# A change to a kernel

A Trainium2 kernel in raw Bass. Each change is traced through the code before it is run; then its result is given, and at the end why.

## The inputs

From the reference program:

~~~python
kernel_name = 'mk_adj_preln_d4_adj_r2_58a23c'
~~~

The reference program's inputs, by name, type and shape:

~~~text
x: float32 [8, 2048, 64]
adj: int32 [2048, 2048]
L0_gnn_W: float32 [64, 64]
L0_gnn_a: float32 [128, 1]
L0_gnn_gamma: float32 [2048]
L0_gnn_beta: float32 [2048]
L1_gnn_Wh: float32 [4, 64, 64]
L1_gnn_bh: float32 [4, 64]
L1_gnn_Wo: float32 [64, 256]
L1_gnn_bo: float32 [64]
L1_gnn_gamma: float32 [64]
L1_gnn_beta: float32 [64]
L2_gnn_weight: float32 [64, 64]
L2_gnn_query: float32 [64, 64]
L2_gnn_key_p: float32 [64, 64]
L3_gnn_W: float32 [64, 64]
L3_gnn_a: float32 [128, 1]
~~~

## The kernel

This version passes the check below. Parts that the changes do not touch are left out, as marked.

~~~python
import concourse.bass as bass
from concourse import mybir
from contextlib import ExitStack
F32 = mybir.dt.float32
F16 = mybir.dt.float16
I32 = mybir.dt.int32
ALU = mybir.AluOpType
ACT = mybir.ActivationFunctionType
AX = mybir.AxisListType
P = 128
B, N, D = 8, 2048, 64
NT = N // P
E = B * D
# ... lines 14 to 16 left out
DK = float(N) ** 0.5
NL = 16
RW = D + 2
# ... lines 20 to 22 left out
SLOTS = [BY_RANK[PLACE_OF.index(t)] for t in range(NT)]
NU = 5
UNITS = [dict(heads=1, w=RW, slope=0.2, factor=1.0 / DK, add=True),
# ... lines 26 to 28 left out
         dict(heads=1, w=RW, slope=0.2, factor=1.0, add=True)]
NRB = 4
LATE = 3
ROWBUF = [max(SLOTS[i::NRB]) * RW * B for i in range(NRB)]
# ... lines 33 to 35 left out
NSC = 3
NHR = 4
NPS = 4
JOB_AT = [0, NT, NT * (HEADS + 1), NT * (HEADS + 2), NT * (HEADS + 3)]
def job(u, t, h=0):
    return JOB_AT[u] + UNITS[u]["heads"] * t + h
def chunks(t):
    K = SLOTS[t]
    n = -(-K // CHUNK)
    return [(K * c // n, K * (c + 1) // n - K * c // n) for c in range(n)]
def act_part(u, n):
    return max(1, n // 4) if UNITS[u]["add"] else n // 3 if u in (1, 2) else n // 2
# ... lines 48 to 50 left out
def count_chunks():
    act = 0
    for u, un in enumerate(UNITS):
        for t in range(NT):
            if un["add"]:
                act += 1
            else:
                for h in range(un["heads"]):
                    for c, (_, n) in enumerate(chunks(t)):
                        CHUNK_OF[u, t, h, c] = len(CHUNK_OF)
                        act += act_part(u, n) > 0
# ... lines 62 to 77 left out
FAR_UNITS = ([dict(layer=0, keys=0, values=0, own=0, w=RW, slope=0.2, factor=1.0 / DK, add=True)]
             + [dict(layer=1, keys=h, values=h, own=h, w=D, slope=None, factor=1.0, add=False)
                for h in range(HEADS)]
             + [dict(layer=1, keys=H2, values=H2, own=None, w=D, slope=None, factor=1.0, add=False)]
             + [dict(layer=2, keys=0, values=1, own=2, w=D, slope=0.01, factor=1.0, add=False)]
             + [dict(layer=3, keys=0, values=0, own=0, w=RW, slope=0.2, factor=1.0, add=True)])
PROJ = [(1, RW), (HEADS, D), (3, D), (1, RW)]
# ... lines 85 to 89 left out
    return 16 * len(range(slot, 4 * NT * (layer + 1), NST))
def far_steps(u):
# ... lines 92 to 104 stand in the diff
    tabs = [nc.dram_tensor(f"tab{l}", (PROJ[l][0] * N, B * PROJ[l][1]), F32, kind="Internal").ap() for l in range(4)]
    h1_rows = nc.dram_tensor("h1_rows", (N, E), F32, kind="Internal").ap()
# ... lines 107 to 109 left out
    tables = [tabs[0], h1_rows, h2_table, h3_rows, tabs[3]]
    owns = [None] + [nc.dram_tensor(f"own{u}", (N, E if u < 4 else B * RW), F32, kind="Internal").ap()
                     for u in range(1, NU)]
    ctx = ExitStack()
    with ctx:
        def sb(name, shape, dt=F32):
            return ctx.enter_context(nc.sbuf_tensor(name, shape, dt))
        def sem(name):
            return ctx.enter_context(nc.semaphore(name))
# ... lines 119 to 122 left out
            def take(width):
                at[0] += width
                assert at[0] <= big_w, at[0]
                return big[:, at[0] - width:at[0]]
            return take
        X = big[:, 0:NT * E].rearrange("p (t e) -> p t e", t=NT)
        take = taker(NT * E)
# ... lines 130 to 141 left out
        nstage = take(NPS * 4 * RW).rearrange("p (s e) -> p s e", s=NPS)
# ... lines 143 to 152 left out
        take = taker(NT * E)
        adjt = take(3 * N).bitcast(I32).rearrange("p (s n) -> p s n", s=3)
        masks = [take(N // 2).bitcast(F16) for _ in range(4)]\
            + [beyond[:, i * N // 2:(i + 1) * N // 2].bitcast(F16) for i in range(2)]
# ... lines 157 to 163 stand in the diff
        classes, classi = take(NV), take(NV).bitcast(I32)
        wload = take(16 * D)
        lists = take(NT * NL).rearrange("p (t k) -> p t k", t=NT)
        ones = take(P)
# ... lines 168 to 176 left out
        take = taker(NT * E)
        far_H = take(NT * E).rearrange("p (t e) -> p t e", t=NT)
        far_out = take(NT * E).rearrange("p (t e) -> p t e", t=NT)
        far_rows = [take(NT * RW) for _ in range(3)]
# ... lines 181 to 190 left out
        WB = [sb("WB0", [P, 1, 2, RW]), sb("WB1", [P, HEADS, 2, D]), sb("WB2", [P, 3, 2, D]),
              sb("WB3", [P, 1, 2, RW])]
# ... lines 193 to 217 left out
        def bank(i, n=1):
            return PS[:, i * 512:(i + n) * 512]
# ... lines 220 to 224 left out
        BACK_BANK = 3
# ... lines 226 to 233 left out
        w_in = sem("w_in")
        iota_made = sem("iota_made")
# ... lines 236 to 242 stand in the diff
        rank_summed = sem("rank_summed")
        rank_taken = sem("rank_taken")
# ... lines 245 to 277 left out
        half_stored = [sem(f"half_stored{i}") for i in range(NPS)]
        pair_scattered = [sem(f"pair_scattered{i}") for i in range(2)]
        half_projected = sem("half_projected")
        half_staged = sem("half_staged")
# ... lines 282 to 357 left out
        def over_d(ap, n):
            return ap.unsqueeze(2).to_broadcast([P, n, D])
        def feature(r):
            return rows64[:, r, :].unsqueeze(1).to_broadcast([P, B, D])
        def width(u):
            return UNITS[u]["w"] * B
        def rows_of(u, t):
            return rowbuf[t % NRB][:, 0:SLOTS[t] * width(u)].rearrange("p (k e) -> p k e", e=width(u))
        def scores(u, t):
            nh, K = UNITS[u]["heads"], SLOTS[t]
            return sc[:, t % NSC, 0:nh * K * B].rearrange("p (h k b) -> p h k b", h=nh, k=K)
# ... lines 369 to 373 left out
        def rows_free(engine, g):
            if g >= NRB:
                u, t = divmod(g - NRB, NT)
                if UNITS[u]["add"]:
# ... lines 378 to 381 left out
        def rows_written(pool, u):
            if u == 0:
                for i in range(NPS):
                    pool.wait_ge(half_stored[i], 16 * (2 * NT // NPS))
# ... lines 386 to 391 left out
        def own_written(sp, u):
            if u == 4:
                for i in range(NPS):
                    sp.wait_ge(half_stored[i], 16 * (2 * NT // NPS) * 2)
# ... lines 396 to 407 left out
        def table_far(u, tab):
            if tab == H2:
                return h2_table
            return tabs[FAR_UNITS[u]["layer"]][tab * N:(tab + 1) * N, :]
# ... lines 412 to 414 left out
        def load_far(sp, u):
# ... lines 416 to 418 left out
            with sp.Fori(0, B) as b:
                sp.wait_ge(far_summed, NT * (B * u + b) + 1)
                for to, tab in zip(far_rows, (un["keys"], un["values"], queries)):
                    rows = table_far(u, tab).rearrange("(t p) (b c) -> p t b c", p=P, b=B)
                    sp.dma_start(to[:, 0:NT * w].rearrange("p (t c) -> p t c", t=NT).unsqueeze(2),
# ... lines 424 to 428 left out
        def load_weights(engine, i):
# ... lines 430 to 435 left out
                             L1_Wo.rearrange("o (h d) -> o h d", h=HEADS)).then_inc(w_in, 16)
            engine.dma_start(wload[D:P, (8 + i) * D:(9 + i) * D], L3_W).then_inc(w_in, 16)
            engine.dma_start(turned_w[0:HEADS, 2, i * D:(i + 1) * D], L1_bh).then_inc(w_in, 16)
        @block.sync
        def _(sp):
            def load_vectors():
                sp.dma_start(turned_w[0:NT, 0, :], L0_gamma.rearrange("(t p) -> t p", p=P)).then_inc(w_in, 16)
                sp.dma_start(turned_w[0:NT, 1, :], L0_beta.rearrange("(t p) -> t p", p=P)).then_inc(w_in, 16)
                sp.dma_start(abc[:, 0, :], L0_a.rearrange("a o -> (a o)").partition_broadcast(P)).then_inc(w_in, 16)
                sp.dma_start(abc[:, 1, :], L3_a.rearrange("a o -> (a o)").partition_broadcast(P)).then_inc(w_in, 16)
                for i, v in enumerate([L1_bo, L1_gamma, L1_beta]):
                    sp.dma_start(rows64[:, i, :], v.partition_broadcast(P)).then_inc(w_in, 16)
            for c in range(NT):
# ... lines 449 to 457 stand in the diff
                                 x[:, t * P:(t + 1) * P, :].rearrange("b n d -> n b d")).then_inc(x_in[t // 2], 16)
            def store_halves(l, t):
                if 0 <= t < NT:
                    for q in range(2):
                        m = 2 * (NT * (l // 3) + t) + q
                        to = tabs[0] if l == 0 else owns[4]
                        sp.wait_ge(half_staged, m + 1)
                        sp.dma_start(to[t * P:(t + 1) * P, q * 4 * RW:(q + 1) * 4 * RW], nstage[:, m % NPS, :])\
                          .then_inc(half_stored[m % NPS], 16)
            for t in range(NT):
                store_halves(0, t)
            by_place = xs.rearrange("(t p) e -> p t e", p=P)
            sp.wait_ge(scattered, 16 * NT)
            sp.dma_start(SI[:, :, :], by_place[:, :, 2 * E:]).then_inc(info_loaded, 16)
            def near():
                def load_self(u, t):
                    if 0 <= t < NT:
                        rows_free(sp, NT * u + t)
                        sp.dma_start(rowbuf[t % NRB][:, 0:width(u)], owns[u][t * P:(t + 1) * P, :])\
                          .then_inc(self_loaded[t % NRB], 16)
                def store_h(l, t):
                    if 0 <= t < NT:
                        k = NT * (0, 0, 2)[l] + t
                        sp.wait_ge(h_made, NT * (l - 1) + t + 1)
                        sp.dma_start(owns[2 * l - 1][t * P:(t + 1) * P, :], hring[:, k % NHR, :])\
                          .then_inc(hrow_stored[k % NHR], 16)
                def store_h2(t):
                    if 0 <= t < NT:
                        sp.wait_ge(h2_out, t + 1)
                        sp.dma_start(owns[2][t * P:(t + 1) * P, :], hring[:, (NT + t) % NHR, :])\
                          .then_inc(hrow_stored[(NT + t) % NHR], 16)
                def load_rows(i):
                    for j, to in enumerate((X, H0)):
                        sp.dma_start(to[:, 4 * i:4 * i + 4, :], by_place[:, 4 * i:4 * i + 4, j * E:(j + 1) * E])\
# ... lines 492 to 497 left out
                for u in range(NU):
# ... lines 499 to 508 left out
                    else:
                        for m in range(NT + 10):
# ... lines 511 to 516 left out
                            if u == 3:
                                store_halves(3, m - 6)
# ... lines 519 to 522 left out
            def far_away():
                def store(layer, t):
                    ng, w = PROJ[layer]
                    for q in range(4):
                        m = 4 * (NT * layer + t) + q
                        to = tabs[layer][0:ng * N, :].rearrange("(g t p) e -> t p g e", g=ng, p=P)
                        sp.wait_ge(staged, m + 1)
                        sp.dma_start(to[t, :, :, 2 * q * w:2 * (q + 1) * w],
# ... lines 531 to 533 left out
                for i in range(NPS):
                    sp.wait_ge(half_stored[i], 16 * (2 * NT // NPS))
                for t in range(NT):
                    sp.dma_start(X[:, t, :].rearrange("p (b d) -> p b d", b=B),
# ... lines 538 to 553 left out
                for b in range(B):
                    sp.dma_start(out[b, :, :].rearrange("(t p) d -> p t d", p=P),
                                 X[:, 0:NT, b * D:(b + 1) * D]).then_inc(out_stored, 16)
# ... lines 557 to 564 left out
        def _(pool):
            pool.memset(ident[:, :], 0.0).then_inc(ident_made, 1)
            pool.memset(ones[:, :], 1.0).then_inc(ident_made, 1)
# ... lines 568 to 571 left out
            pool.iota(classi, pattern=[[-1, NV]], base=NV - 1, channel_multiplier=0).then_inc(iota_made, 1)
# ... lines 573 to 576 left out
            pool.memset(averaging[D:P, D:P], 1.0 / D).then_inc(consts_made, 1)
            pool.wait_ge(ident_made, 3)
            pool.wait_ge(consts_made, 3)
# ... lines 580 to 589 stand in the diff
                                   pattern=[[1, P if q == 4 else E]], channel_multiplier=-1).then_inc(triangle_made, 1)
            for c in range(NT):
# ... lines 592 to 595 left out
                pool.tensor_tensor(own_bits[:, c, :], mine, ident[:, :], ALU.mult).then_inc(own_found, 1)
# ... lines 597 to 605 left out
            def near():
# ... lines 607 to 621 left out
                def centre(l, t):
                    if 0 <= t < NT:
# ... lines 624 to 626 left out
                        pool.tensor_tensor(bd(norm_rows(l, t)), bd(X[:, t, :]), over_d(stats[:, 1, v], B), ALU.subtract)\
                            .then_inc(centred, 1)
                def weigh(u, t, h):
                    if 0 <= t < NT:
                        g, S, rows = NT * u + t, scores(u, t), rows_of(u, t)
# ... lines 632 to 634 left out
                        for c, (k, n) in enumerate(chunks(t)):
# ... lines 636 to 638 left out
                            n -= act_part(u, n)
                            for j in range(n):
                                ins = pool.tensor_tensor(bd(wbuf[:, i % NWB, j, :]), bd(rows[:, k + j, :]),
                                                         over_d(S[:, h, k + j, :], B), ALU.mult)
                            ins.then_inc(pool_weighed, 1)
                def finish2(m):
                    t = m - 5
                    if 0 <= t < NT:
                        pool.wait_ge(o_scaled, t + 1)
                        pool.tensor_tensor(bd(no[:, t % 4, :]), bd(no[:, t % 4, :]), feature(1), ALU.mult)\
                            .then_inc(o_affine, 1)
                def put_rows(u, t):
                    if 0 <= t < NT:
                        if u == 4:
                            at = 2 * t % NPS
                            pool.wait_ge(half_staged, 2 * (NT + t) + 2)
                            rows, to = nstage[:, at:at + 2, :].rearrange("p i e -> p (i e)"), pair_scattered[t % 2]
                        else:
                            pool.wait_ge(*((h_made, t + 1), (h2_out, t + 1), (h_made, NT + t + 1))[u - 1])
                            rows, to = hring[:, t % NHR, :], hrow_scattered[t % NHR]
                        pool.indirect_dma_start(out=tables[u], out_offset=bass.IndirectOffsetOnAxis(ap=node[:, t, :], axis=0),
                                                in_=rows, in_offset=None).then_inc(to, 16)
                def put_back(t):
                    if 0 <= t < NT:
                        pool.wait_ge(x_final, t + 1)
                        pool.indirect_dma_start(out=finished, out_offset=bass.IndirectOffsetOnAxis(ap=node[:, t, :], axis=0),
                                                in_=X[:, t, :], in_offset=None).then_inc(put_in_order, 16)
                def add_beta(t):
                    pool.wait_ge(x_added, t + 1)
                    pool.tensor_tensor(bd(X[:, t, :]), bd(X[:, t, :]), feature(2), ALU.add).then_inc(beta_added, 1)
# ... lines 669 to 704 left out
            def far_away():
                def centre(layer, t):
                    if layer < 3 and 0 <= t < NT:
                        n, v = NT * layer + t, slice(B * t, B * (t + 1))
                        pool.wait_ge(mean_made, n + 1)
                        pool.tensor_tensor(bd(far_H[:, t, :]), bd(X[:, t, :]), over_d(stats[:, 1, v], B), ALU.subtract)\
                            .then_inc(centred, 1)
                def finish(u, i):
# ... lines 713 to 724 left out
                    if u == HEADS + 1 and 3 <= i <= NT + 2:
# ... lines 726 to 728 left out
                        pool.tensor_tensor(bd(o), bd(o), over_d(ln[:, 1, (t % 2) * B:(t % 2 + 1) * B], B), ALU.mult)\
                            .then_inc(z_affine, 1)
                        pool.wait_ge(z_affine, 3 * t + 1)
                        pool.tensor_tensor(bd(o), bd(o), feature(1), ALU.mult).then_inc(z_affine, 1)
# ... lines 733 to 735 left out
                        pool.tensor_tensor(X[:, t, :], o, X[:, t, :], ALU.add).then_inc(x1_made, 1)
# ... lines 737 to 756 left out
        def _(act):
# ... lines 758 to 791 left out
            def take_turned(to):
# ... lines 793 to 795 left out
                act.activation(to, turn_bank(k), ACT.Copy).then_inc(turn_freed, 1)
            def halves(l, t, parts):
                if 0 <= t < NT:
                    for q in parts:
                        m = 2 * (NT * (l // 3) + t) + q
                        act.wait_ge(half_projected, m + 1)
                        if m >= NPS:
                            act.wait_ge(half_stored[m % NPS], 16 * (m // NPS))
# ... lines 804 to 806 left out
                        act.activation(nstage[:, m % NPS, :], b[:, 0:4 * RW], ACT.Copy).then_inc(half_staged, 1)
            def rows_step(s):
                halves(0, s - 5, (0, 1))
                t = s - 5
                if 0 <= t < NT:
                    act.wait_ge(h0_back, t + 1)
                    act.activation(XH[t][:, E:2 * E], bank(BACK_BANK), ACT.Copy).then_inc(xh_made, 1)
                if s == RANK_STEP + 1:
                    act.wait_ge(tiles_counted, 1)
                    act.activation(counts, bank(BACK_BANK), ACT.Copy).then_inc(counts_made, 1)
# ... lines 817 to 827 left out
                if 0 <= t < NT:
                    act.wait_ge(xvar_made, t + 1)
                    if t >= 4:
                        act.wait_ge(h0_made, t - 3)
                    act.activation(rT[:, t % 4, :], bank(7), ACT.Ln, bias=epsc[:, 0:1]).then_inc(xvar_logged, 1)
                    act.wait_ge(xvar_logged, t + 1)
# ... lines 834 to 840 stand in the diff
                    rows_step(s)
            for s in range(sum(len(v) for v in STEPS_WITH.values()), NT + 6):
                rows_step(s)
            def near():
# ... lines 845 to 865 left out
                def exp(u, t):
                    if 0 <= t < NT:
                        act.wait_ge(scored, NT * u + t + 1)
                        S = sc[:, t % NSC, 0:UNITS[u]["heads"] * SLOTS[t] * B]
                        act.activation(S, S, ACT.Exp).then_inc(exped, 1)
                def weigh(u, t, h):
                    if 0 <= t < NT:
                        g, S, rows = NT * u + t, scores(u, t), rows_of(u, t)
# ... lines 874 to 876 left out
                        for c, (k, n) in enumerate([(0, SLOTS[t])] if UNITS[u]["add"] else chunks(t)):
                            a = act_part(u, n)
                            if not UNITS[u]["add"] and a and CHUNK_OF[u, t, h, c] >= NWB:
                                act.wait_ge(chunk_summed, CHUNK_OF[u, t, h, c] - NWB + 1)
                            for j in range(n - a, n):
                                for b in range(B):
                                    row = rows[:, k + j, :].rearrange("p (b c) -> p b c", b=B)[:, b, 0:D]
                                    to = row if UNITS[u]["add"] else \
                                        wbuf[:, CHUNK_OF[u, t, h, c] % NWB, j, b * D:(b + 1) * D]
                                    ins = act.activation(to, row, ACT.Copy, scale=S[:, h, k + j, b:b + 1])
# ... lines 887 to 1089 left out
        def _(pe):
# ... lines 1091 to 1106 left out
                pe.matmul(pps[1 + h % 2][:, h * D:(h + 1) * D], wload[lo:lo + D, (4 + 2 * hh) * D:(6 + 2 * hh) * D],
                          wload[lo:lo + D, (4 + 2 * hh) * D:(5 + 2 * hh) * D], start=True, stop=True)
# ... lines 1109 to 1115 stand in the diff
                                   start=True, stop=True)
                mm.then_inc(tiles_counted, 1)
                pe.wait_ge(counts_made, 1)
                pe.matmul(bank(BACK_BANK), before, onehot, start=True, stop=False)
                for q in range(4):
                    mm = pe.matmul(bank(BACK_BANK), counts[:, q * P:(q + 1) * P], later[:, q, :], start=False, stop=(q == 3))
# ... lines 1122 to 1125 left out
            def turn(to, rows):
                for q in range(4):
                    mm = pe.transpose(to[:, q * P:(q + 1) * P], rows[:, q * P:(q + 1) * P], ident[:, :])
# ... lines 1129 to 1135 left out
            def half(l, t, q, hT_):
                m = 2 * (NT * (l // 3) + t) + q
                b = bank(4 + q) if l == 0 else bank(7 - 6 * q)
                if t >= 1:
                    pe.wait_ge(half_staged, m - 1)
                for i in range(2):
                    mm = pe.matmul(b[:, i * 2 * RW:(i + 1) * 2 * RW], hT_[:, (2 * q + i) * P:(2 * q + i + 1) * P],
# ... lines 1143 to 1147 left out
            for s in range(NT + 5):
# ... lines 1149 to 1164 left out
                if 0 <= t < NT:
# ... lines 1166 to 1172 left out
                    if s == RANK_STEP + 1:
                        pe.wait_ge(rank_taken, 1)
                    turn(bank(BACK_BANK), h0T[:, t % 4, :]).then_inc(h0_back, 1)
                if s == RANK_STEP:
# ... lines 1177 to 1180 left out
            pe.matmul(bank(7)[:, 0:1], ones, small[:, 15, 0:1], start=True, stop=True).then_inc(bad_summed, 1)
            def near():
                def add_up(u, t, h=0):
                    if u == 1:
                        to = bank(2 * (job(1, t, h) % 2))
                    elif UNITS[u]["add"]:
                        to = bank(t % 4)
                    else:
                        to = bank(t % 2 if u == 2 else 0)
                    if UNITS[u]["add"]:
# ... lines 1191 to 1193 left out
                        K = SLOTS[t]
                        for k in range(K):
                            mm = pe.matmul(to.rearrange("p (b d) -> p b d", b=B), ident[:, :],
                                           rows[:, k, :].rearrange("p (b c) -> p b c", b=B)[:, :, 0:D],
                                           start=(k == 0), stop=(k == K - 1))
                        mm.then_inc(summed, 1)
                    else:
                        parts = chunks(t)
                        if u == 2:
                            pe.matmul(to.rearrange("p (b d) -> p b d", b=B), ident[:, :], feature(0), start=True, stop=False)
                        for c, (_, n) in enumerate(parts):
                            i, a = CHUNK_OF[u, t, h, c], act_part(u, n)
# ... lines 1206 to 1208 left out
                            for k in range(n):
                                first, last = c == 0 and k == 0, c == len(parts) - 1 and k == n - 1
                                if u == 2:
                                    mm = pe.matmul(to, ident[:, :], wbuf[:, i % NWB, k, :], start=False, stop=last)
                                else:
                                    for q in range(4):
                                        mm = pe.matmul(to[:, q * P:(q + 1) * P], wbuf[:, i % NWB, k, q * P:(q + 1) * P],
# ... lines 1216 to 1240 left out
                pe.wait_ge(half_staged, 2 * NT)
# ... lines 1242 to 1322 left out
            def far_away():
# ... lines 1324 to 1362 left out
                def attend_far(u):
                    un = FAR_UNITS[u]
                    w, kw = un["w"], 2 if un["add"] else D
                    keys, values, queries = (r[:, 0:NT * w].rearrange("p (t c) -> p t c", t=NT) for r in far_rows)
# ... lines 1367 to 1370 left out
                    with pe.Fori(0, B) as b:
# ... lines 1372 to 1378 left out
                        with pe.Fori(0, NT) as t:
# ... lines 1380 to 1391 left out
                            for c in range(NT):
                                mm = pe.matmul(tps[0][:, 0:D], far_pT[:, c * P:(c + 1) * P], values[:, c, 0:D],
# ... lines 1394 to 1411 left out
        def _(dve):
            done = [order_done, 0]
            def run(ins):
                done[1] += 1
                ins.then_inc(done[0], 1)
                dve.wait_ge(done[0], done[1])
            def tell(ins, to, value):
                ins.then_inc(to, 1)
                dve.wait_ge(to, value)
            deg, clamped, rank, place1, place = (small[:, i, :] for i in (0, 2, 3, 4, 1))
# ... lines 1422 to 1424 left out
            run(dve.memset(epsc[:, :], EPS))
            for s in (far_summed, far_bias_made, far_scored):
# ... lines 1427 to 1433 stand in the diff
                dve.wait_ge(w_copied, 2)
                for i in range(2):
                    lo, hi = i * D, (i + 1) * D
                    for l, wb in enumerate((WB[0], WB[3])):
                        for to, half in ((D, 1), (D + 1, 0)):
                            run(dve.tensor_tensor(wtmp[lo:hi, :], wb[lo:hi, 0, i, 0:D],
                                                  abc[lo:hi, l, half * D:(half + 1) * D], ALU.mult))
                            ins = dve.tensor_reduce(wb[lo:hi, 0, i, to:to + 1], wtmp[lo:hi, :], AX.X, ALU.add)
# ... lines 1442 to 1445 left out
            def tell_classes():
                dve.wait_ge(mask_made, NT)
                run(dve.tensor_scalar(clamped, deg, float(NV - 1), None, ALU.min))
                hot = onehot.rearrange("p (v t) -> p v t", v=NV)
                tell(dve.tensor_tensor(hot, clamped.unsqueeze(1).to_broadcast([P, NV, NT]),
# ... lines 1451 to 1459 stand in the diff
                    if further:
                        run(dve.tensor_scalar(tmp, rank, float(P * r), float(P * further), ALU.is_ge, ALU.mult))
                        run(dve.tensor_tensor(place, place, tmp, ALU.add))
                tell(dve.tensor_copy(placei[:, :], place), place_made, 1)
            def find_caps():
                run(dve.memset(cap, float(BY_RANK[-1])))
                for t in range(NT - 1):
                    if BY_RANK[t] > BY_RANK[t + 1]:
                        run(dve.tensor_scalar(tmp, rank, float(P * (t + 1)), float(BY_RANK[t] - BY_RANK[t + 1]),
                                              ALU.is_lt, ALU.mult))
                        run(dve.tensor_tensor(cap, cap, tmp, ALU.add))
            def end_row(t):
# ... lines 1472 to 1474 left out
                tell(dve.scalar_tensor_tensor(h0T[:, t % 4, :], bank(C_BANK[t % 3]), 0.0, rT[:, t % 4, :], ALU.max, ALU.mult),
                     h0_made, t + 1)
            for c in range(NT):
                dve.wait_ge(own_cleared, c + 1)
                tell(dve.tensor_tensor(ranked, masks[c % len(masks)], codes, ALU.mult), mask_used, c + 1)
                for q in range(4):
                    run(dve.max(cand[:, 0, q * 8:(q + 1) * 8], ranked[:, q * (N // 4):(q + 1) * (N // 4)]))
                run(dve.max(lists[:, c, 0:8], cand[:, 0, :]))
                run(dve.match_replace(cand[:, 1, :], lists[:, c, 0:8], cand[:, 0, :], 0.0))
# ... lines 1484 to 1494 stand in the diff
                        run(dve.memset(xi[:, :, 2 + NL:3 + NL], 0.0))
                if c == RANKED_AFTER:
                    tell_classes()
                for part, (lo, hi) in enumerate(INFO_PARTS):
                    if c == hi - 1:
                        xi = XI[0] if part == 0 else XI[1][:, lo - 7:hi - 7, :]
                        run(dve.tensor_scalar(valid[:, lo:hi, :], lists[:, lo:hi, :], 0.0, None, ALU.is_gt))
                        run(dve.tensor_scalar(lists[:, lo:hi, :], lists[:, lo:hi, :], -1.0, 0.0, ALU.add, ALU.max))
                        run(dve.tensor_copy(xi[:, :, 2:2 + NL].bitcast(I32), lists[:, lo:hi, :]))
                        tell(dve.tensor_scalar(xi[:, :, 3 + NL:2 + 2 * NL], valid[:, lo:hi, 0:NL - 1], -NEG, NEG,
# ... lines 1505 to 1511 stand in the diff
            run(dve.tensor_reduce(diag, own_bits, AX.X, ALU.add))
            run(dve.tensor_reduce(nvalid, valid[:, :, :], AX.X, ALU.add))
            run(dve.tensor_tensor(bad, deg, cap, ALU.is_gt))
# ... lines 1515 to 1518 left out
            tell(dve.tensor_reduce(allbad, bad, AX.X, ALU.add), bad_made, 1)
# ... lines 1520 to 1522 left out
            def near():
                done[:] = [after_order, 0]
                dve.wait_ge(info_loaded, 16)
                def row_mean(l, s):
                    if 0 <= s < NT:
                        n, v = NT * (l - 1) + s, slice(B * s, B * (s + 1))
                        run(dve.tensor_reduce(stats[:, 0, v], bd(X[:, s, :]), AX.X, ALU.add))
                        tell(dve.tensor_scalar(stats[:, 1, v], stats[:, 0, v], 1.0 / D, None, ALU.mult), mean_made, n + 1)
                def variance(l, s):
                    if 0 <= s < NT:
                        n, v = NT * (l - 1) + s, slice(B * s, B * (s + 1))
                        dve.wait_ge(squared, n + 1)
                        tell(dve.tensor_reduce(stats[:, 2, v], bd(sqn[:, n % 2, :]), AX.X, ALU.add), var_made, n + 1)
                def end_norm(l, s):
                    if 0 <= s < NT:
                        n, v, h = NT * (l - 1) + s, slice(B * s, B * (s + 1)), norm_rows(l, s)
                        dve.wait_ge(sd_made, n + 1)
                        tell(dve.scalar_tensor_tensor(bd(h), bd(h), 0.0, over_d(stats[:, 3, v], B), ALU.max, ALU.mult),
                             h_made, n + 1)
                def lower(u, t):
                    if 0 <= t < NT:
                        nh, K, S = UNITS[u]["heads"], SLOTS[t], scores(u, t)
                        S2 = S
                        if UNITS[u]["slope"] is not None:
                            S2 = sc2[:, 0:K * B].rearrange("p (h k b) -> p h k b", h=1, k=K)
                            run(dve.scalar_tensor_tensor(S2[:, 0, :, :], S[:, 0, :, :], UNITS[u]["slope"], S[:, 0, :, :],
                                                         ALU.mult, ALU.max))
                        mb = gbias[:, t, 0:K].unsqueeze(1).unsqueeze(3).to_broadcast([P, nh, K, B])
                        top = mx[:, 0, 0:nh * B].rearrange("p (h b) -> p h b", h=nh)
                        if UNITS[u]["factor"] == 1.0:
                            run(dve.tensor_tensor(S, S2, mb, ALU.add))
                        else:
                            run(dve.scalar_tensor_tensor(S[:, 0, :, :], S2[:, 0, :, :], UNITS[u]["factor"], mb[:, 0, :, :],
                                                         ALU.mult, ALU.add))
# ... lines 1557 to 1562 stand in the diff
                        total = mx[:, 1, 0:nh * B].rearrange("p (h b) -> p h b", h=nh)
# ... lines 1564 to 1569 stand in the diff
                    g = NT * u + t
                    if t >= NSC:
                        dve.wait_ge(pool_weighed, CHUNKS_BY[g - NSC])
# ... lines 1573 to 1575 left out
                def add_terms(u, t):
                    if 0 <= t < NT:
                        K = SLOTS[t]
                        rows_here(u, t)
                        rows = rows_of(u, t).rearrange("p k (b c) -> p k b c", b=B)
                        run(dve.tensor_tensor(scores(u, t)[:, 0, :, :], rows[:, :, :, D],
                                              rows[:, 0, :, D + 1].unsqueeze(1).to_broadcast([P, K, B]), ALU.add))
                        lower(u, t)
                def weigh(u, t):
# ... lines 1585 to 1591 stand in the diff
                    pr = prod[:, 0:n * E].rearrange("p (k e) -> p k e", k=n)
                    if u == 1:
                        return dve.tensor_tensor(pr.rearrange("p k (q c) -> p k q c", q=4),
                                                 rows.rearrange("p k (q c) -> p k q c", q=4),
                                                 q_half(h // 2, h).unsqueeze(1).to_broadcast([P, n, 4, 2 * D]), ALU.mult)
                    mine = bank(4 + t % (4 if u == 2 else 2))
                    return dve.tensor_tensor(pr, rows, mine.unsqueeze(1).to_broadcast([P, n, E]), ALU.mult)
                def reduce(u, t, h, k, n):
                    run(dve.tensor_reduce(scores(u, t)[:, h, k:k + n, :].rearrange("p k b -> p (k b)"),
                                          bd(prod[:, 0:n * E]), AX.X, ALU.add))
# ... lines 1602 to 1607 left out
                def bn_scale(t):
                    if 0 <= t < NT:
# ... lines 1610 to 1613 left out
                        run(dve.tensor_tensor(b[:, 10:11], b[:, 9:10], gamma[:, t, :], ALU.mult))
                        run(dve.tensor_tensor(b[:, 12:13], b[:, 6:7], b[:, 10:11], ALU.mult))
# ... lines 1616 to 1623 left out
                def elu_add(t):
                    if 0 <= t < NT:
                        o = no[:, t % 4, :]
                        run(dve.scalar_tensor_tensor(X[:, t, :], o, 0.0, X[:, t, :], ALU.max, ALU.add))
                        dve.wait_ge(elu_exped, t + 1)
                        tell(dve.scalar_tensor_tensor(X[:, t, :], na[:, t % 2, :], -1.0, X[:, t, :], ALU.add, ALU.add),
                             x_added, t + 1)
                def finish2(m):
                    t = m - 5
                    if 0 <= t < NT:
                        dve.wait_ge(o_affine, t + 1)
                        dve.wait_ge(beta_added, t + 1)
                        tell(dve.tensor_tensor(X[:, t, :], no[:, t % 4, :], X[:, t, :], ALU.add), x1_added, t + 1)
# ... lines 1637 to 1641 left out
                    if 0 <= t < NT:
                        o, mean = no[:, t % 4, :], ln[:, 0, (t % 2) * B:(t % 2 + 1) * B]
                        dve.wait_ge(o_relu, t + 1)
                        tell(dve.scalar_tensor_tensor(o, bank(t % 2), 0.2, o, ALU.mult, ALU.add), sum_used, t + 1)
                        run(dve.tensor_reduce(mean, bd(o), AX.X, ALU.add))
                        tell(dve.tensor_scalar(mean, mean, -1.0 / D, None, ALU.mult), z_mean, t + 1)
# ... lines 1648 to 1681 left out
                for u in (2, 3):
                    for m in range(NT + 10):
                        divide(u, m - 1)
                        t = m - 4
                        if u == 2 and 0 <= t < NT:
# ... lines 1687 to 1690 left out
                            tell(dve.tensor_tensor(nshift[:, v], ln[:, 0, v], ln[:, 1, v], ALU.mult), z_shift, t + 1)
                            if t >= NT - LATE:
                                o = no[:, t % 4, :]
                                run(dve.tensor_tensor(bd(o), bd(o), over_d(ln[:, 1, v], B), ALU.mult))
# ... lines 1695 to 1709 left out
                        else:
# ... lines 1711 to 1713 left out
                            if 0 <= t < NT:
                                dve.wait_ge(z_made, NT * HEADS + t + 1)
                                tell(dve.tensor_tensor(X[:, t, :], bank(6), X[:, t, :], ALU.add), sum_used, NT + t + 1)
                            row_mean(3, t)
                for m in range(NT + 3):
# ... lines 1719 to 1723 left out
                    if 0 <= t < NT:
                        dve.wait_ge(summed, NT + t + 1)
                        tell(dve.scalar_tensor_tensor(X[:, t, :], bank(t % 4), 0.0, X[:, t, :], ALU.max, ALU.add),
                             x_final, t + 1)
            def far_away():
# ... lines 1729 to 1811 left out
                def attend_far(u):
# ... lines 1813 to 1818 left out
                    with dve.Fori(0, B) as b:
                        m = B * u + b
                        at = [0]
                        def chain(ins, before):
                            at[0] += 1
                            ins.then_inc(done, 1)
                            dve.wait_ge(done, before + at[0])
                        before = b * (ops_b + NT * ops_t)
# ... lines 1827 to 1842 left out
                        with dve.Fori(0, NT) as t:
                            n = NT * m + t
                            at[0] = 0
                            before = b * (ops_b + NT * ops_t) + ops_b + t * ops_t
                            dve.wait_ge(far_adj_loaded, 16 * (n + 1))
                            dve.tensor_scalar(far_bias, far_adj, 0.0, NEG, ALU.is_le, ALU.mult).then_inc(far_bias_made, 1)
# ... lines 1849 to 1859 left out
                            dve.tensor_scalar(far_sum[:, 2:3], far_sum[:, 1:2], -1.0, None, ALU.mult).then_inc(far_masked, 1)
# ... lines 1861 to 1868 left out
                            to = far_out[:, bass.ds(t, 1), bass.ds(b * D, D)].rearrange("p o d -> p (o d)")
# ... lines 1870 to 1923 left out
~~~

## The check

Each version is built for the chip and then run in the instruction-level simulator with its race detector on. The run must end, and the outputs must be finite and agree with the reference within bounds. A version can fail by a data race, a semaphore race, a deadlock, NaN or inf, wrong values, a read of memory that it has not written, or a refusal by the build. The simulator fills memory that was never written with NaN and refuses most reads of bytes that still belong to an earlier tile.

## Change 1, to the kernel above

~~~diff
--- before.py
+++ after.py
@@ -92,13 +92,13 @@
     return NT + (LAG[u] + PREP - 1 if u in LAG else 5)
 NV = 32
 INFO_PARTS = [(0, 7), (7, 12), (12, NT)]
-RANKED_AFTER = 11
-RANK_STEP = 9
-ROWS_ENDED = {5: [0], 6: [1], 8: [2], 9: [3], 10: [4], 11: [5, 6], 12: [7, 8], 13: [9, 10], 14: [11, 12],
-              15: [13, 14, 15]}
-STEPS_WITH = {3: [0], 4: [1], 6: [2], 7: [3], 9: [4], 10: [5], 12: [6], 13: [7], 15: [8]}
-X_WITH = {0: [0], 1: [1], 3: [2], 4: [3], 6: [4], 7: [5], 9: [6], 10: [7], 12: [8], 13: [9],
-          15: [10, 11, 12, 13, 14, 15]}
+RANKED_AFTER = 13
+RANK_STEP = 11
+ROWS_ENDED = {4: [0], 5: [1], 6: [2], 7: [3], 8: [4], 9: [5], 10: [6], 11: [7], 12: [8], 13: [9], 14: [10, 11],
+              15: [12, 13, 14, 15]}
+STEPS_WITH = {3: [0], 4: [1], 5: [2], 6: [3], 7: [4], 8: [5], 9: [6], 10: [7], 11: [8], 12: [9], 13: [10], 15: [11]}
+X_WITH = {0: [0], 1: [1], 2: [2], 3: [3], 5: [4], 6: [5], 7: [6], 8: [7], 9: [8], 10: [9], 11: [10], 12: [11],
+          13: [12, 13], 15: [14, 15]}
 def program(nc, x, adj, L0_W, L0_a, L0_gamma, L0_beta, L1_Wh, L1_bh, L1_Wo, L1_bo, L1_gamma, L1_beta,
             L2_weight, L2_query, L2_key, L3_W, L3_a, out):
     xs = nc.dram_tensor("xs", (N, 2 * E + NI), F32, kind="Internal").ap()
@@ -157,7 +157,7 @@
         ranked = take(N // 2).bitcast(F16)
         codes = take(N // 2).bitcast(F16)
         later = take(4 * E // 2).bitcast(F16).rearrange("p (q s) -> p q s", q=4)
-        triangle = take(2 * E).rearrange("p (i s) -> p i s", i=2)
+        standing = take(E)
         before, ones16 = (take(P // 2).bitcast(F16) for _ in range(2))
         onehot = take(E // 2).bitcast(F16)
         counts = take(E // 2).bitcast(F16)
@@ -236,7 +236,6 @@
         ident_made = sem("ident_made")
         consts_made = sem("consts_made")
         triangle_made = sem("triangle_made")
-        triangle_cast = sem("triangle_cast")
         onehot_made = sem("onehot_made")
         tiles_counted = sem("tiles_counted")
         counts_made = sem("counts_made")
@@ -449,9 +448,8 @@
                 if c >= 3:
                     sp.wait_ge(mask_made, c - 2)
                 sp.dma_start(adjt[:, c % 3, :], ADJ[:, c, :]).then_inc(adj_loaded[c % 3], 16)
-                if c == 2:
+                if c == 1:
                     load_weights(sp, 1)
-                if c == 3:
                     load_vectors()
                 for t in X_WITH.get(c, []):
                     sp.dma_start(XH[t][:, 0:E].rearrange("p (b d) -> p b d", b=B),
@@ -580,10 +578,9 @@
             pool.tensor_tensor(centring[:, :], ident[:, :], averaging[:, :], ALU.subtract).then_inc(consts_made, 1)
             for w in (*WB, WoB, MB):
                 pool.memset(w[:, :, :, :], 0.0).then_inc(consts_made, 1)
+            pool.memset(ones16, 1.0).then_inc(triangle_made, 1)
             def make_triangle(q):
-                t = triangle[:, q % 2, 0:P if q == 4 else E]
-                if q >= 2:
-                    pool.wait_ge(triangle_cast, q)
+                t = before if q == 4 else later[:, q, :]
                 pool.memset(t, 1.0).then_inc(consts_made, 1)
                 pool.wait_ge(consts_made, 10 + q + 1)
                 pool.affine_select(out=t, in_=t, compare_op=ALU.is_gt, fill=0.0, base=0 if q == 4 else -P * q,
@@ -834,7 +831,7 @@
                     act.activation(rT[:, t % 4, :], rT[:, t % 4, :], ACT.Exp, scale=-0.5).then_inc(xvar_rooted, 1)
             for c in range(NT):
                 make_mask(c)
-                if c == 1:
+                if c == 2:
                     double_weights()
                     double_products()
                 for s in STEPS_WITH.get(c, []):
@@ -1109,7 +1106,7 @@
             pe.matmul(pps[1][:, HEADS * D:(HEADS + 1) * D], wqk[0:D, 1, :], wqk[0:D, 0, 0:D],
                       start=True, stop=True).then_inc(w_multiplied, 1)
             def find_ranks():
-                pe.wait_ge(triangle_cast, 6)
+                pe.wait_ge(triangle_made, 6)
                 pe.wait_ge(onehot_made, 1)
                 for q in range(4):
                     mm = pe.matmul(bank(BACK_BANK)[:, q * P:(q + 1) * P], onehot[:, q * P:(q + 1) * P], ones16,
@@ -1427,7 +1424,6 @@
                 tell(dve.memset(far_sum[:, :], 0.0), s, 1)
             dve.wait_ge(ident_made, 3)
             dve.wait_ge(iota_made, 3)
-            tell(dve.tensor_copy(ones16, ones), triangle_cast, 1)
             run(dve.tensor_copy(codes, codei))
             run(dve.tensor_copy(classes, classi))
             def make_terms():
@@ -1451,9 +1447,8 @@
                                        classes.unsqueeze(2).to_broadcast([P, NV, NT]), ALU.is_equal), onehot_made, 1)
             def find_places():
                 dve.wait_ge(rank_summed, 1)
-                earlier = triangle[:, 0, :]
-                tell(dve.tensor_tensor(earlier, bank(BACK_BANK), onehot, ALU.mult), rank_taken, 1)
-                run(dve.tensor_reduce(rank, earlier.rearrange("p (v t) -> p t v", v=NV), AX.X, ALU.add))
+                tell(dve.tensor_tensor(standing, bank(BACK_BANK), onehot, ALU.mult), rank_taken, 1)
+                run(dve.tensor_reduce(rank, standing.rearrange("p (v t) -> p t v", v=NV), AX.X, ALU.add))
                 run(dve.tensor_scalar(place, rank, float(P * PLACE_OF[0]), None, ALU.add))
                 for r in range(1, NT):
                     further = PLACE_OF[r] - PLACE_OF[r - 1] - 1
@@ -1484,11 +1479,6 @@
                 run(dve.max(lists[:, c, 8:16], cand[:, 1, :]))
                 if c == 3:
                     make_terms()
-                if 2 <= c < 7:
-                    q = c - 2
-                    dve.wait_ge(triangle_made, q + 1)
-                    tell(dve.tensor_copy(before if q == 4 else later[:, q, :], triangle[:, q % 2, 0:P if q == 4 else E]),
-                         triangle_cast, q + 2)
                 if c == 7:
                     for xi, (lo, hi) in zip(XI, ((0, 7), (7, NT))):
                         run(dve.tensor_copy(xi[:, :, NI - 1].bitcast(I32), iot[:, lo:hi]))
@@ -1505,7 +1495,7 @@
                                                ALU.mult, ALU.add), lists_made, part + 1)
                 for t in ROWS_ENDED.get(c, []):
                     end_row(t)
-                if c == RANKED_AFTER:
+                if c == RANKED_AFTER + 1:
                     find_places()
             find_caps()
             dve.wait_ge(own_cleared, NT)
@@ -1557,6 +1547,8 @@
                         run(dve.tensor_reduce(top, S.rearrange("p h k b -> p h b k"), AX.X, ALU.max))
                         tell(dve.tensor_tensor(S, S, top.unsqueeze(2).to_broadcast([P, nh, K, B]), ALU.subtract),
                              scored, NT * u + t + 1)
+                def kept_in_bank(n):
+                    return bank(7)[:, 0:n * B].rearrange("p (k b) -> p k b", k=n)
                 def divide(u, t):
                     if 0 <= t < NT:
                         nh, K, S = UNITS[u]["heads"], SLOTS[t], scores(u, t)
@@ -1564,6 +1556,10 @@
                         dve.wait_ge(exped, NT * u + t + 1)
                         run(dve.tensor_reduce(total, S.rearrange("p h k b -> p h b k"), AX.X, ALU.add))
                         run(dve.reciprocal(total, total))
+                        if UNITS[u]["add"]:
+                            n = K - act_part(u, K)
+                            run(dve.tensor_tensor(kept_in_bank(n), S[:, 0, 0:n, :], total.to_broadcast([P, n, B]), ALU.mult))
+                            K, S = K - n, S[:, :, n:K, :]
                         tell(dve.tensor_tensor(S, S, total.unsqueeze(2).to_broadcast([P, nh, K, B]), ALU.mult),
                              normed, NT * u + t + 1)
                 def rows_here(u, t):
@@ -1585,7 +1581,7 @@
                     if 0 <= t < NT:
                         n = SLOTS[t] - act_part(u, SLOTS[t])
                         v = rows_of(u, t)[:, 0:n, :].rearrange("p k (b c) -> p k b c", b=B)[:, :, :, 0:D]
-                        tell(dve.tensor_tensor(v, v, scores(u, t)[:, 0, 0:n, :].unsqueeze(3).to_broadcast([P, n, B, D]),
+                        tell(dve.tensor_tensor(v, v, kept_in_bank(n).unsqueeze(3).to_broadcast([P, n, B, D]),
                                                ALU.mult), dve_weighed, NT * (u // 4) + t + 1)
                 def multiply(u, t, h, k, n):
                     rows = rows_of(u, t)[:, k:k + n, :]
~~~

### Trace

1. Hunks in order.
 - Constants: `RANKED_AFTER` 11 to 13, `RANK_STEP` 9 to 11, new `ROWS_ENDED`, `STEPS_WITH`, `X_WITH`.
 - `triangle` (2E columns) becomes `standing` (E columns).
 - Semaphore `triangle_cast` is removed.
 - SP: weights and vectors are both loaded at c == 1.
 - Pool: memset of `ones16`; triangles are built directly in `later` and `before`.
 - ACT: `double_weights` and `double_products` move from c == 1 to c == 2.
 - PE: `find_ranks` waits on `triangle_made` 6.
 - DVE: the ones16 cast and the five triangle casts go; `find_places` uses `standing` and moves to c == RANKED_AFTER + 1 = 14.
 - DVE near: the kept weights of add units go to bank 7, and `weigh` reads them there.

2. Tables. Flattened, `STEPS_WITH` holds 0..11, twelve values, and the tail `range(sum(len(v) ...), NT + 6)` starts at 12. `X_WITH` lists 0..15 once each, and so does `ROWS_ENDED`. Nothing is skipped.

3. Triangle counts. `pool.memset(ones16, 1.0)` adds 1 and five `affine_select` calls add 5, all on Pool. The wait for 6 is the full total, so completion order does not matter. The wait `10 + q + 1` on `consts_made` still counts one memset per q, because the ones16 memset raises another semaphore. `before` has P/2 fp32 columns, so P fp16, matching the q == 4 pattern; `later[:, q, :]` has E. Both targets are SBUF and private, so the dropped `triangle_cast` wait protected only the two-slot ring that is gone. No printed wait on `triangle_cast` remains. The call site of `make_triangle` is left out.

4. `standing` is written by the product of `bank(BACK_BANK)` and `onehot`, and then read by the reduce after `tell` has waited. It has one PSUM input and one SBUF input, which is legal. Allocation shrinks by 512 columns.

5. Bank 7 in `divide`, u = 0. `total` is [P, 1, B], broadcast to [P, n, B]; S[:, 0, 0:n, :] is [P, n, B]. With K = 13, n = 10, so 80 fp32 are written at the start of bank 7. The write is fp32 from VectorE, legal by the Trainium skill's PSUM page. The right side `K - n, S[:, :, n:K, :]` is evaluated with the old K, so S keeps 3 slots. ACT takes j in range(K - a, K), exactly those 3. `weigh` has one PSUM input, also legal.

6. Can another engine hold bank 7 then? `half` with l = 3, q = 0 uses `bank(7 - 6 * q)` = 7. ACT copies it to `nstage` and raises `half_staged`; Pool's `put_rows(4)` waits on that before the scatter. Unit 4's rows are gathered from that table, though the gather's waits are not fully printed. Unit 2's use of banks 4..7 follows unit 0's add_up, which needs the weighed rows. The bank is single-buffered, so divide(t+1) must follow weigh(t). The call order in the near loops is left out; both run on DVE, and `run`/`tell` wait on completion.

7. Is the rank exchange still free of a cycle? At c == 13 `tell_classes` waits `mask_made` 16. ACT reaches mask 15 after steps 0..10 (`13: [10]`). Mask 15 needs older masks used, and DVE has used 0..13. Steps up to 10 need PE steps up to about 10, which precede `find_ranks` in step 11. `onehot_made` is then raised, PE sums the tiles, ACT in `rows_step(12)` (RANK_STEP + 1) makes counts, and PE raises `rank_summed`. This part closes.

8. Next, PE step 12: `if s == RANK_STEP + 1: pe.wait_ge(rank_taken, 1)`. PE stops there until DVE runs `find_places`. In DVE's c == 14 body, `for t in ROWS_ENDED.get(c, []): end_row(t)` comes first, with `14: [10, 11]`, and only then `if c == RANKED_AFTER + 1: find_places()`. So end_row(10) and end_row(11) must finish while PE is no further than step 12.

9. What does end_row(11) need? It reads `bank(C_BANK[t % 3])` and `rT[:, t % 4, :]`; rT comes from ACT's Ln of bank 7 after `xvar_made`, followed by Exp. A row therefore passes through PE as a transpose, a projection into C_BANK and a variance sum into bank 7, with copies or squares on another engine between. The PE loop runs to `range(NT + 5)`, and ACT takes h0_back at s - 5, so the last PE stage of a row appears to trail by about 4 steps. The exact variance lag is in left-out lines.

10. Compare the passing numbers. There RANK_STEP was 9, PE stopped at step 10, and DVE before `find_places` ended rows only up to 6 (`11: [5, 6]`). Row 6 is four behind step 10, the row whose h0T that very step turns. Now PE stops at step 12, whose turned row is 8 at that lag, yet rows up to 11 must have ended. Row 11's variance sum would need a lag of at most 1. With transpose at lag 0 and projection at lag 1, the variance falls at lag 2, in PE step 13, behind the wait.

11. The cycle would be: DVE in end_row(11) waits for ACT's root of row 11; ACT waits `xvar_made` 12; PE would issue that sum in step 13 but waits in step 12 for `rank_taken`; `rank_taken` comes from `find_places`, behind end_row(11) in DVE's order. It depends on no timing. Row 10 would still fit, at step 12 ahead of the wait.

12. Weight loads: ACT's `double_weights` at c == 2 follows SP's loads at c == 1. SP waits on `mask_made` only from c >= 3, so no cycle appears in the printed lines.

13. Weighing. The bank 7 move and the fp16 triangles hold on the printed lines, apart from the call order noted. The most serious place is end_row(10, 11) ahead of `find_places`, against the PE wait in step 12. A variance lag of 2 or more gives a deadlock on every schedule; only a lag of 1 would escape. The forecast is a hang, with uncertainty from the unprinted lag.

Verdict before the run: it deadlocks (chance of passing: 35 in 100).

### Result

The version deadlocked.

~~~text
DeadlockException: Deadlock detected!
simulate(): machine quiescent with 40 timeline(s) still parked — deadlock:
  core 0 I-108: parked on SemWait { wait: SyncWait { sync_type: semaphore, id: 103, ant_name: Some("mask_made"), wait_mode: sem_ge_imm, wait_value: Some(12), wait_reg: None }, receive_overhead_ns: 0 }
  core 0 I-11445: parked on SemWait { wait: SyncWait { sync_type: semaphore, id: 174, ant_name: Some("half_staged"), wait_mode: sem_ge_imm, wait_value: Some(5), wait_reg: None }, receive_overhead_ns: 29 }
  core 0 I-1559: parked on SemWait { wait: SyncWait { sync_type: semaphore, id: 103, ant_name: Some("mask_made"), wait_mode: sem_ge_imm, wait_value: Some(12), wait_reg: None }, receive_overhead_ns: 35 }
[cut]
~~~

## Trying a fix

`mask_made` has stopped below 12, and `half_staged` below 5; the message is cut. The 12 fits SP's `sp.wait_ge(mask_made, c - 2)` at c == 14; the 5 fits PE's `half` for t = 3, q = 0, with m - 1 = 5. The new `STEPS_WITH` puts step 7 at ACT's c == 10, after eleven masks. Its `halves` reaches m = 4 and waits for `half_stored[0]`, which SP raises only after its load loop. That loop needs `mask_made` 13. Formerly step 7 stood at c == 13, after 14 masks. SP must store rows 0 to 4 inside the loop; this keeps the faster steps. Step 11 of the trace names a second likely cycle: rows ended ahead of `find_places`. Its lag rests on left-out lines, so the old relation, rows up to `RANK_STEP` - 3, is restored.

~~~diff
--- before.py
+++ after.py
@@ -95,5 +95,5 @@
 RANKED_AFTER = 13
 RANK_STEP = 11
-ROWS_ENDED = {4: [0], 5: [1], 6: [2], 7: [3], 8: [4], 9: [5], 10: [6], 11: [7], 12: [8], 13: [9], 14: [10, 11],
+ROWS_ENDED = {4: [0], 5: [1], 6: [2], 7: [3], 8: [4], 9: [5], 10: [6], 11: [7], 12: [8], 14: [9, 10, 11],
               15: [12, 13, 14, 15]}
 STEPS_WITH = {3: [0], 4: [1], 5: [2], 6: [3], 7: [4], 8: [5], 9: [6], 10: [7], 11: [8], 12: [9], 13: [10], 15: [11]}
@@ -445,4 +445,12 @@
                 for i, v in enumerate([L1_bo, L1_gamma, L1_beta]):
                     sp.dma_start(rows64[:, i, :], v.partition_broadcast(P)).then_inc(w_in, 16)
+            def store_halves(l, t):
+                if 0 <= t < NT:
+                    for q in range(2):
+                        m = 2 * (NT * (l // 3) + t) + q
+                        to = tabs[0] if l == 0 else owns[4]
+                        sp.wait_ge(half_staged, m + 1)
+                        sp.dma_start(to[t * P:(t + 1) * P, q * 4 * RW:(q + 1) * 4 * RW], nstage[:, m % NPS, :])\
+                          .then_inc(half_stored[m % NPS], 16)
             for c in range(NT):
                 if c >= 3:
@@ -455,13 +463,6 @@
                     sp.dma_start(XH[t][:, 0:E].rearrange("p (b d) -> p b d", b=B),
                                  x[:, t * P:(t + 1) * P, :].rearrange("b n d -> n b d")).then_inc(x_in[t // 2], 16)
-            def store_halves(l, t):
-                if 0 <= t < NT:
-                    for q in range(2):
-                        m = 2 * (NT * (l // 3) + t) + q
-                        to = tabs[0] if l == 0 else owns[4]
-                        sp.wait_ge(half_staged, m + 1)
-                        sp.dma_start(to[t * P:(t + 1) * P, q * 4 * RW:(q + 1) * 4 * RW], nstage[:, m % NPS, :])\
-                          .then_inc(half_stored[m % NPS], 16)
-            for t in range(NT):
+                store_halves(0, c - 11)
+            for t in range(NT - 11, NT):
                 store_halves(0, t)
             by_place = xs.rearrange("(t p) e -> p t e", p=P)
@@ -1494,8 +1495,8 @@
                         tell(dve.tensor_scalar(xi[:, :, 3 + NL:2 + 2 * NL], valid[:, lo:hi, 0:NL - 1], -NEG, NEG,
                                                ALU.mult, ALU.add), lists_made, part + 1)
+                if c == RANKED_AFTER + 1:
+                    find_places()
                 for t in ROWS_ENDED.get(c, []):
                     end_row(t)
-                if c == RANKED_AFTER + 1:
-                    find_places()
             find_caps()
             dve.wait_ge(own_cleared, NT)
~~~

SP now stores row c - 11 after issuing load c, so rows 0 to 4 leave before ACT's steps 7 to 11 need their slots. Each such store waits only for staging that needs older masks. The order and counts of `half_stored` stay the same. `find_places` now precedes rows 9 to 11, so PE's wait for `rank_taken` cannot stand behind them. The risks are left-out waits in the row pipeline and the untested use of bank 7. Chance of passing: 77 in 100.

The patched version passed the check.

The patched version was not run on a chip, but its pass confirms that storing inside the load loop breaks the cycle. "SP must store rows 0 to 4 inside the loop" is false: only rows 0 and 1 must, since ACT reaches step 9 with `mask_made` 13. Later loads now queue behind stores of rows 0 to 3. Moving row 9 and `find_places` guards a lag guessed from left-out lines; no run tested it alone.

## Why change 1 failed

The deciding rule comes from the code: each queue waits in its own program order, so a release placed after a loop cannot come before that loop's last wait is met. The passing kernel was protected only by placement: ACT had made enough masks for SP's whole loop before it first needed a slot of `nstage` back. Moving `find_places` concerns another wait. Such a semaphore cycle would hang a chip too; not run there.

The trace in hindsight. Right outcome, wrong cause: steps 8 to 11 blame `end_row` ahead of `find_places` at c = 14. DVE cannot get there, since mask 11 is never made.

Step 7 is false: "ACT reaches mask 15 after steps 0..10". ACT stops at its own step 7, so "This part closes" fails. Step 12's "no cycle appears in the printed lines" holds for the weight loads it speaks of, but not for SP's loop as a whole. Step 13's "only a lag of 1 would escape" is false: ACT's wait in its step 7 hangs this version whatever the lag.

Steps 9 to 11 rest on a left-out variance lag. The patched version puts `find_places` first and moves row 9 behind it, so it lacks that order; whether the order alone would hang is not run.

The deadlock settles neither the bank 7 call order nor the gather's waits; the patched version keeps bank 7 and passed with the race detector on.

To carry over. When work on a small ring is moved earlier in one engine's program, find the first trip that needs a slot freed. Check that the freeing engine reaches that release without waiting on something the stalled engine does later.
